# A change to a kernel

A Trainium2 kernel in raw Bass. Each change is traced through the code before it is run; then its result is given, and at the end why.

## The inputs

From the reference program:

~~~python
kernel_name = 'mk_xattn_ffn_d1_seqx_r8_ed7b4d'
~~~

The reference program's inputs, by name, type and shape:

~~~text
x: float32 [2, 512, 128]
ctx_1024: float32 [2, 32, 128]
L0_xattn_Wq: float32 [128, 128]
L0_xattn_bq: float32 [128]
L0_xattn_Wk: float32 [128, 128]
L0_xattn_bk: float32 [128]
L0_xattn_Wv: float32 [128, 128]
L0_xattn_bv: float32 [128]
L0_xattn_Wo: float32 [128, 128]
L0_xattn_bo: float32 [128]
L0_ffn_gate_weight: float32 [32, 128]
L0_ffn_e_score_correction_bias: float32 [32]
L0_ffn_experts_gate_up: float32 [32, 128, 128]
L0_ffn_experts_down: float32 [32, 128, 64]
L0_ffn_shared_gate_w: float32 [128, 128]
L0_ffn_shared_up_w: float32 [128, 128]
L0_ffn_shared_down_w: float32 [128, 128]
~~~

## The kernel

This version passes the check below. Parts that the changes do not touch are left out, as marked.

~~~python
from contextlib import ExitStack
import concourse.bass as bass
from concourse import mybir
F32 = mybir.dt.float32
F32R = mybir.dt.float32r
BF16 = mybir.dt.bfloat16
ALU = mybir.AluOpType
ACT = mybir.ActivationFunctionType
AXIS_X = mybir.AxisListType.X
P = 128
B = 2
SEQ = 512
TPB = SEQ // P
T = B * SEQ
HEADS, HD, KEYS = 16, 8, 32
HPG = P // KEYS
HG = HEADS // HPG
VE_W = HPG * HD + HPG
EXPERTS, GROUPS, TOP_GROUPS, TOP_K = 32, 8, 4, 6
EPG = EXPERTS // GROUPS
ROUTE_SCALE = 2.5
INTER = 64
PAIRS = EXPERTS // 2
W_GU, W_D = 2 * P, P
# ... lines 25 to 51 stand in the diff
W_CUTS = [0, 3, 6, 11, PAIRS + 1]
EPS = 1e-5
SENTINEL = -3.0e38
TAKEN = 3.0e38
SMALL = [("ctx4T", B * P), ("wk", P), ("wq", P), ("bq", 1), ("bk", 1),
         ("wv", P), ("wo", P), ("bv", P), ("bo", P), ("gate", EXPERTS), ("ebias", EXPERTS)]
def columns(names):
    at, where = 0, {}
    for name, n in names:
        where[name] = (at, at + n)
        at += n
    return where, at
SMALL_AT, SMALL_W = columns(SMALL)
SMALL_CUTS = [0, SMALL_AT["wv"][0], SMALL_W]
def xattn_moe(nc, x_tok, small_in, weights_in, route_rows, out_t):
    ctx = ExitStack()
    with ctx:
        def sb(name, shape, dt=F32):
            return ctx.enter_context(nc.sbuf_tensor(name, shape, dt))
        def sem(name):
            return ctx.enter_context(nc.semaphore(name))
        routes = sb("routes", [P, SLOTS * SEQ])
        x, xn, xb, att, y = (routes[:, n * T:(n + 1) * T] for n in range(5))
        probs = routes[:, 5 * T:(5 + HG) * T].rearrange("p (b g s) -> p b g s", b=B, g=HG)
        small = sb("small", [P, SMALL_W])
        raw_w = sb("raw_w", [P, (PAIRS + 1) * W_PAIR])
# ... lines 78 to 81 left out
        warm = sb("warm", [P, SEQ], BF16)
        ident = sb("ident", [P, P])
        head_of_row = sb("head_of_row", [P, HEADS])
# ... lines 85 to 92 stand in the diff
        kblk_lo = sb("kblk_lo", [P, B, HEADS, KEYS], F32R)
        v_rep = sb("v_rep", [P, B, P])
        v_ext = sb("v_ext", [P, B, HG, VE_W])
# ... lines 96 to 117 left out
        gate_hi = sb("gate_hi", [P, EXPERTS], F32R)
        gate_lo = sb("gate_lo", [P, EXPERTS], F32R)
        score_t = sb("score_t", [EXPERTS, T])
        sfc = sb("sfc", [P, B, TPB, EXPERTS])
        g_pad = GROUPS + TOP_GROUPS
        e_pad = EXPERTS + 8 - TOP_K
# ... lines 124 to 128 left out
        e_mark = sb("e_mark", [P, B, TPB, e_pad])
        chosen = sb("chosen", [P, B, TPB, EXPERTS])
        ch_sum = sb("ch_sum", [P, B, TPB])
# ... lines 132 to 141 stand in the diff
        h = [sb(f"h{j}", [P, SEQ]) for j in range(H_BUFS)]
        h_hi = [q_hi[:, j * SEQ:(j + 1) * SEQ] for j in range(2)]
        h_lo = [q_lo[:, j * SEQ:(j + 1) * SEQ] for j in range(2)]
        result = att_t
        def high_weight_at(pair):
            if pair in DVE_HIGH:
                return w_hi_dve_ready, DVE_HIGH.index(pair) + 1
            return w_hi_ready, pair + 1 - len([p for p in DVE_HIGH if p < pair])
        def ring_at(n):
            return W_PAIR + n % RING * SEQ
        def gu(n):
            return raw_w[:, ring_at(n):ring_at(n) + SEQ]
        def split_under(n):
            return (ring_at(n) + SEQ - 1) // W_PAIR + 1
        bank = [ctx.enter_context(nc.psum_tensor(f"bank{i}", [P, SEQ], F32)) for i in range(8)]
# ... lines 157 to 165 left out
        router_bank = [bank[7], bank[7]]
        acc = [bank[0], bank[1]]
        gate_bank = [bank[2], bank[4]]
        up_bank = [bank[6], bank[3]]
        spread_bank = bank[5]
        def per_batch(name):
            return [sem(f"{name}_b{b}") for b in range(B)]
        x_in = per_batch("x_in")
# ... lines 174 to 181 stand in the diff
        ident_set = sem("ident_set")
        heads_set = sem("heads_set")
# ... lines 184 to 193 left out
        w_lo_ready = sem("w_lo_ready")
        gu_pool_ready = sem("gu_pool_ready")
        h_lo_ready = sem("h_lo_ready")
        table = sem("table")
# ... lines 198 to 205 left out
        w_hi_dve_ready = sem("w_hi_dve_ready")
# ... lines 207 to 210 left out
        comb_hi_ready = sem("comb_hi_ready")
        comb_rows_ready = per_batch("comb_rows_ready")
        silu_ready = sem("silu_ready")
        up_read = sem("up_read")
        h_hi_ready = sem("h_hi_ready")
# ... lines 216 to 231 left out
        comb_lo_ready = sem("comb_lo_ready")
        gu_ready = sem("gu_ready")
        h_ready = sem("h_ready")
        last_gu_ready = sem("last_gu_ready")
        kv_done = sem("kv_done")
        xn_t_done = per_batch("xn_t_done")
# ... lines 238 to 241 left out
        av_done = [[sem(f"av_done_b{b}_{half}") for half in range(2)] for b in range(B)]
# ... lines 243 to 247 left out
        comb_rows_done = per_batch("comb_rows_done")
        gate_done = sem("gate_done")
        up_done = sem("up_done")
        spread_done = sem("spread_done")
        down_done = sem("down_done")
        def unit(n):
            return (0, n) if n <= PAIRS else (1, (n - PAIRS) % (PAIRS + 1))
        def routed(n):
# ... lines 256 to 265 stand in the diff
            i = b * TPB + t
            return tensor[:, i * w:(i + 1) * w]
        def row(tensor, b):
            return tensor[:, b * SEQ:(b + 1) * SEQ]
        def stretch(tensor, b, lo, hi):
# ... lines 271 to 278 stand in the diff
            return router_bank[b][:, SEQ // 2:SEQ // 2 + TPB * EXPERTS].rearrange("p (t e) -> p t e", t=TPB)
        def group_marks(b):
            return router_bank[b][:, 0:TPB * GROUPS].rearrange("p (t g) -> p t g", t=TPB)
        def chosen_scale(b):
            return router_bank[b][:, TPB * GROUPS:TPB * GROUPS + TPB]
        def chosen_inverse(b):
            return router_bank[b][:, TPB * GROUPS + TPB:TPB * GROUPS + 2 * TPB]
# ... lines 286 to 289 left out
        def _(sp):
            for n in range(2):
                sp.dma_start(row(x, n), x_tok[:, n * SEQ:(n + 1) * SEQ]).then_inc(x_in[n], 16)
                lo, hi = SMALL_CUTS[n:n + 2]
                sp.dma_start(small[:, lo:hi], small_in[:, lo:hi]).then_inc(small_in_s[n], 16)
            for n, (lo, hi) in enumerate(zip(W_CUTS, W_CUTS[1:])):
                sp.dma_start(raw_w[:, lo * W_PAIR:hi * W_PAIR],
                             weights_in[:, lo * W_PAIR:hi * W_PAIR]).then_inc(w_in[n], 16)
            def rows(b):
# ... lines 299 to 318 stand in the diff
            sp.dma_start(stretch(out_t, 1, 0, 2), stretch(result, 1, 0, 2)).then_inc(out_done, 16)
            sp.wait_ge(out_done, 16 * 3)
        @block.gpsimd
        def _(pool):
            steps = [0]
            def step(ins):
                steps[0] += 1
                ins.then_inc(pool_step, 1)
                pool.wait_ge(pool_step, steps[0])
            nc.gpsimd.memset(eps_col[:], EPS).then_inc(eps_set, 1)
            nc.gpsimd.memset(warm[:], 0.0).then_inc(warm_set, 1)
            step(nc.gpsimd.memset(ident[:], 0.0))
            nc.gpsimd.affine_select(out=ident[:], in_=ident[:], compare_op=ALU.not_equal, fill=1.0, base=0,
                                    pattern=[[-1, P]], channel_multiplier=1).then_inc(ident_set, 1)
            step(nc.gpsimd.memset(head_of_row[:], 1.0))
            step(nc.gpsimd.affine_select(out=head_of_row[:], in_=head_of_row[:], compare_op=ALU.is_ge, fill=0.0,
                                         base=0, pattern=[[-HD, HEADS]], channel_multiplier=1))
            nc.gpsimd.affine_select(out=head_of_row[:], in_=head_of_row[:], compare_op=ALU.is_ge, fill=0.0,
                                    base=HD - 1, pattern=[[HD, HEADS]], channel_multiplier=-1).then_inc(heads_set, 1)
            step(nc.gpsimd.memset(local_head[:], 1.0))
            step(nc.gpsimd.affine_select(out=local_head[:], in_=local_head[:], compare_op=ALU.is_ge, fill=0.0,
                                         base=0, pattern=[[-KEYS, HPG], [0, HD]], channel_multiplier=1))
            step(nc.gpsimd.affine_select(out=local_head[:], in_=local_head[:], compare_op=ALU.is_ge, fill=0.0,
                                         base=KEYS - 1, pattern=[[KEYS, HPG], [0, HD]], channel_multiplier=-1))
            step(nc.gpsimd.memset(neg_pick[:], -1.0))
            nc.gpsimd.affine_select(out=neg_pick_r[:].rearrange("p g (h k) -> p g h k", h=HPG),
                                    in_=neg_pick[:].rearrange("p g (h k) -> p g h k", h=HPG),
                                    compare_op=ALU.is_equal, fill=0.0, base=0,
                                    pattern=[[-HPG, HG], [-1, HPG], [0, KEYS]],
                                    channel_multiplier=1).then_inc(neg_pick_set, 1)
            step(nc.gpsimd.memset(minus_half[:], -0.5))
            nc.gpsimd.memset(smax[:], 0.0).then_inc(smax_set, 1)
            def keys_high(b):
                nc.gpsimd.tensor_tensor(kblk_hi[:, b], keys_of(k_hi, b), head_mask(),
                                        ALU.mult).then_inc(kblk_hi_ready[b], 1)
            def keys_low(b):
                pool.wait_ge(kv_read, 1)
                nc.gpsimd.tensor_tensor(kblk_lo[:, b], keys_of(k_lo, b), head_mask(),
                                        ALU.mult).then_inc(kblk_lo_ready[b], 1)
            def values(b):
                pool.wait_ge(kv_read, 2)
                mask = local_head[:].rearrange("p h d -> p (h d)").unsqueeze(1).broadcast_to([P, HG, HPG * HD])
                nc.gpsimd.tensor_tensor(v_ext[:, b, :, 0:HPG * HD],
                                        v_rep[:, b].rearrange("p (g c) -> p g c", g=HG), mask,
                                        ALU.mult).then_inc(vext_ready[b], 1)
# ... lines 364 to 366 left out
            def with_bias(b):
                pool.wait_ge(small_in_s[1], 16)
                pool.wait_ge(x_in[b], 16)
                nc.gpsimd.tensor_tensor(row(xb, b).rearrange("p (t f) -> p t f", t=TPB),
                                        row(x, b).rearrange("p (t f) -> p t f", t=TPB),
# ... lines 372 to 380 stand in the diff
                pool.wait_ge(var2_ready[b], count)
                nc.gpsimd.tensor_tensor(rstd2[:, v], var_eps[:, v], minus_half[:, lo:hi],
                                        ALU.pow).then_inc(rstd2_ready[b], 1)
            def gated(n):
                pool.wait_ge(silu_ready, n + 1)
# ... lines 386 to 394 stand in the diff
            pool.wait_ge(xn_dve_ready, 2)
            keys_high(0)
# ... lines 397 to 406 left out
                low_weights(pair)
            deviation(0, 0, 2, 1)
# ... lines 409 to 419 stand in the diff
            low_weights(13)
            gated(2)
            low_weights(14)
            for n in range(3, K + 1):
                gated(n)
# ... lines 425 to 429 left out
            for n in range(3, UNITS):
                if n not in RAW_DOWN:
                    low_part(n)
        @block.scalar
        def _(act):
            tables = [0]
            def load_table(func):
                if tables[0]:
                    act.wait_ge(table, tables[0])
                tables[0] += 1
                nc.scalar.activation(act_scratch[:], eps_col[:], func).then_inc(table, 1)
            def deviation(b):
                v = slice(b * TPB, (b + 1) * TPB)
                act.wait_ge(var_ready[b], 1)
                nc.scalar.activation(std[:, v], mv[:, v, 1], ACT.Sqrt, bias=eps_col[:]).then_inc(std_ready[b], 1)
            def normalise(b, tiles):
                act.wait_ge(nmr_ready[b], 1)
                for t in tiles:
                    i = b * TPB + t
                    nc.scalar.activation(tile_of(xn, b, t), tile_of(x, b, t), ACT.Identity, bias=nmr[:, i:i + 1],
                                         scale=rstd[:, i:i + 1]).then_inc(xn_act_ready[b], 1)
            def normalise_again(b, tiles, count):
                act.wait_ge(nmr2_ready[b], count)
                for t in tiles:
                    i = b * TPB + t
                    nc.scalar.activation(tile_of(yn, b, t), tile_of(y, b, t), ACT.Identity, bias=nmr2[:, i:i + 1],
                                         scale=rstd2[:, i:i + 1]).then_inc(yn_ready[b], 1)
            def evacuate(dst, src, wait, n, ready):
                act.wait_ge(wait, n)
                nc.scalar.activation(dst, src, ACT.Copy).then_inc(ready, 1)
# ... lines 460 to 467 left out
            def sigmoid(b):
                act.wait_ge(logits_done[b], 1)
                nc.scalar.activation(row(score_t, b), router_bank[b][0:EXPERTS, :],
                                     ACT.Sigmoid).then_inc(sigmoid_ready[b], 1)
            def high_weights(*pairs):
                for pair in pairs:
# ... lines 474 to 480 stand in the diff
                if n >= 2:
                    act.wait_ge(*gated_at(n - 2))
                nc.scalar.activation(act_g[n % 2][:], gate_bank[n % 2][:], ACT.Silu).then_inc(silu_ready, 1)
            def up_out(n):
                act.wait_ge(up_done, n + 1)
# ... lines 486 to 499 stand in the diff
            load_table(ACT.Sqrt)
            act.wait_ge(kv_done, 1)
            nc.scalar.activation(k_hi[:], k_ps[:, 0:B * KEYS], ACT.Identity, bias=part("bk")).then_inc(k_hi_ready, 1)
            deviation(0)
            normalise(0, (2, 3))
            evacuate(row(xn_hi, 0), xn_bank[0][:], xn_t_done[0], 1, xn_hi_ready[0])
# ... lines 506 to 509 left out
            evacuate(row(xn_hi, 1), xn_bank[1][:], xn_t_done[1], 1, xn_hi_ready[1])
            high_weights(0)
            evacuate(row(smax_t, 0), smax_bank[0][:], smax_t_done[0], 1, smax_t_ready[0])
# ... lines 513 to 516 left out
            evacuate(stretch(att_t, 0, 0, 2), att_bank[0][0][:, 0:2 * P], att_t_done[0], 1, att_t_ready[0])
            high_weights(9)
            evacuate(stretch(att_t, 0, 2, 4), att_bank[0][1][:, 2 * P:4 * P], att_t_done[0], 2, att_t_ready[0])
            evacuate(row(smax_t, 1), smax_bank[1][:], smax_t_done[1], 1, smax_t_ready[1])
# ... lines 521 to 523 left out
            evacuate(stretch(yn_hi, 0, 0, 2), yn_bank[0][0][:, 0:2 * P], yn_t_done[0], 1, yn_hi_ready[0])
            normalise_again(0, (2, 3), 1)
            evacuate(stretch(yn_hi, 0, 2, 4), yn_bank[0][1][:, 2 * P:4 * P], yn_t_done[0], 2, yn_hi_ready[0])
# ... lines 527 to 533 left out
            high_part(0)
# ... lines 535 to 539 left out
            silu(3)
            up_out(3)
# ... lines 542 to 571 stand in the diff
            for half in range(2):
                nc.scalar.activation(stretch(result, 1, 2 * half, 2 * half + 2),
                                     acc[1][:, 2 * half * P:2 * (half + 1) * P],
                                     ACT.Copy).then_inc(result_ready[1 + half], 1)
# ... lines 576 to 578 left out
        def _(dve):
# ... lines 580 to 585 left out
            def step(ins):
                mark(ins)
                settle()
# ... lines 589 to 595 left out
            def reciprocal_deviation(b):
                v = slice(b * TPB, (b + 1) * TPB)
                dve.wait_ge(std_ready[b], 1)
                step(nc.vector.reciprocal(rstd[:, v], std[:, v]))
                nc.vector.scalar_tensor_tensor(nmr[:, v], mv[:, v, 0], -1.0, rstd[:, v], ALU.mult,
                                               ALU.mult).then_inc(nmr_ready[b], 1)
            def normalise(b, tiles):
                for t in tiles:
                    i = b * TPB + t
                    nc.vector.tensor_scalar(tile_of(xn, b, t), tile_of(x, b, t), mv[:, i, 0:1], rstd[:, i:i + 1],
                                            ALU.subtract, ALU.mult).then_inc(xn_dve_ready, 1)
            def low_of(lo, hi, src, hi_ready, count, ready):
                dve.wait_ge(hi_ready, count)
                nc.vector.tensor_tensor(lo, src, hi.bitcast(F32), ALU.subtract).then_inc(ready, 1)
# ... lines 610 to 613 left out
            def high_weights(*pairs):
                for pair in pairs:
# ... lines 616 to 622 stand in the diff
                    dve.wait_ge(smax_set, 1)
                nc.vector.tensor_reduce(out=smax[:, b * TPB + t, 0:HEADS],
                                        in_=bank[6 + t % 2][:].rearrange("p (h k) -> p h k", k=KEYS),
                                        op=ALU.max, axis=AXIS_X).then_inc(smax_ready[b], 1)
            def attended(b, half):
# ... lines 628 to 632 left out
                step(nc.vector.reciprocal(dens, sums[:, :, HPG * HD:VE_W]))
                nc.vector.tensor_tensor(
                    att[:, i * P:(i + 2) * P].rearrange("p (g h d) -> p g h d", h=HPG, d=HD),
                    sums[:, :, 0:HPG * HD].rearrange("p g (h d) -> p g h d", d=HD),
                    dens.unsqueeze(3).broadcast_to([P, 2 * HG, HPG, HD]), ALU.mult).then_inc(att_ready[b], 1)
            def residual(b, lo, hi, count):
                dve.wait_ge(proj_done[b], count)
                dve.wait_ge(xb_ready[b], 1)
                nc.vector.tensor_tensor(stretch(y, b, lo, hi), proj_bank[b][lo // 2][:, lo * P:hi * P],
                                        stretch(xb, b, lo, hi), ALU.add).then_inc(y_ready[b], 1)
                dve.wait_ge(y_ready[b], count)
                mark(moments(y, stats2, mv2, b, lo, hi))
                settle()
                v = slice(b * TPB + lo, b * TPB + hi)
                nc.vector.tensor_scalar(var_eps[:, v], mv2[:, v, 1], EPS, 0.0, ALU.add,
                                        ALU.add).then_inc(var2_ready[b], 1)
            def shift_again(b, lo, hi, count):
                v = slice(b * TPB + lo, b * TPB + hi)
                dve.wait_ge(rstd2_ready[b], count)
                nc.vector.scalar_tensor_tensor(nmr2[:, v], mv2[:, v, 0], -1.0, rstd2[:, v], ALU.mult,
                                               ALU.mult).then_inc(nmr2_ready[b], 1)
            def normalise_again(b, tiles, count):
                dve.wait_ge(rstd2_ready[b], count)
                for t in tiles:
                    i = b * TPB + t
                    nc.vector.tensor_scalar(tile_of(yn, b, t), tile_of(y, b, t), mv2[:, i, 0:1], rstd2[:, i:i + 1],
                                            ALU.subtract, ALU.mult).then_inc(yn_ready[b], 1)
            def route_groups(b):
                dve.wait_ge(score_back[b], 1)
                step(nc.vector.tensor_tensor(sfc[:, b], router_scores(b),
                                             part("ebias").unsqueeze(1).broadcast_to([P, TPB, EXPERTS]), ALU.add))
                step(nc.vector.tensor_reduce(out=g_max[:, b, :, 0:GROUPS],
                                             in_=sfc[:, b].rearrange("p t (g e) -> p t g e", e=EPG),
                                             op=ALU.max, axis=AXIS_X))
                for t in range(TPB):
                    mark(nc.vector.max(g_top[:, b, t], g_max[:, b, t, 0:GROUPS]))
                settle()
                mark(nc.vector.memset(g_top[:, b, :, TOP_GROUPS:8], SENTINEL))
            def mark_groups(b):
                settle()
                for t in range(TPB):
                    mark(nc.vector.match_replace(out=g_mark[:, b, t], in_to_replace=g_top[:, b, t],
                                                 in_values=g_max[:, b, t], imm_value=TAKEN))
                settle()
                step(nc.vector.tensor_scalar(group_marks(b), g_mark[:, b, :, 0:GROUPS], TAKEN, None, ALU.is_equal))
                mark(nc.vector.tensor_tensor(
                    masked[:, b, :, 0:EXPERTS].rearrange("p t (g e) -> p t g e", e=EPG),
                    sfc[:, b].rearrange("p t (g e) -> p t g e", e=EPG),
                    group_marks(b).unsqueeze(3).broadcast_to([P, TPB, GROUPS, EPG]), ALU.mult))
            def route_experts(b):
                settle()
                for t in range(TPB):
                    mark(nc.vector.max(e_top[:, b, t], masked[:, b, t, 0:EXPERTS]))
                settle()
                step(nc.vector.memset(e_top[:, b, :, TOP_K:8], SENTINEL))
                for t in range(TPB):
                    mark(nc.vector.match_replace(out=e_mark[:, b, t], in_to_replace=e_top[:, b, t],
                                                 in_values=masked[:, b, t], imm_value=TAKEN))
            def route_weights(b):
                settle()
                step(nc.vector.scalar_tensor_tensor(chosen[:, b], e_mark[:, b, :, 0:EXPERTS], TAKEN, router_scores(b),
                                                    ALU.is_equal, ALU.mult))
                step(nc.vector.tensor_reduce(out=ch_sum[:, b], in_=chosen[:, b], op=ALU.add, axis=AXIS_X))
                step(nc.vector.tensor_scalar(chosen_scale(b), ch_sum[:, b], 1e-20, 1.0 / ROUTE_SCALE, ALU.add, ALU.mult))
                step(nc.vector.reciprocal(chosen_inverse(b), chosen_scale(b)))
# ... lines 698 to 735 stand in the diff
            step(nc.vector.tensor_copy(wq_hi[:], part("wq")))
            reciprocal_deviation(0)
# ... lines 738 to 754 left out
            step(nc.vector.tensor_copy(gate_hi[:], part("gate")))
# ... lines 756 to 764 left out
            residual(0, 0, 2, 1)
            residual(0, 2, 4, 2)
            normalise_again(0, (0, 1), 1)
# ... lines 768 to 772 left out
            gated(0)
            dve.wait_ge(pads_set, 2)
            route_groups(0)
            mark_groups(0)
            route_experts(0)
# ... lines 778 to 810 stand in the diff
                nc.tensor.matmul(out, lhs_t[0], rhs[0], start=start, stop=False)
                nc.tensor.matmul(out, lhs_t[1], rhs[0], start=False, stop=False)
            def low(out, lhs_t, rhs, stop=True):
                return nc.tensor.matmul(out, lhs_t[0], rhs[1], start=False, stop=stop)
# ... lines 815 to 822 left out
            def query_low(b):
                pe.wait_ge(xn_lo_ready[b], 1)
                low(q_bank[b][:], (wq_hi[:], wq_lo[:]), (row(xn_hi, b), row(xn_lo, b))).then_inc(q_done[b], 1)
            def scores(b, t):
# ... lines 827 to 833 left out
                elif b:
# ... lines 835 to 872 left out
            def head_sums(b, half, g):
# ... lines 874 to 878 left out
                for t in range(2):
                    at = (t * HG + g) * VE_W
# ... lines 881 to 888 left out
            def project(b, lo, hi, count):
                pe.wait_ge(att_t_ready[b], count)
# ... lines 891 to 894 left out
            def turn_yn(b, lo, hi):
                pe.wait_ge(yn_ready[b], hi)
                turn(yn_bank[b][lo // 2], yn, b, lo, hi).then_inc(yn_t_done[b], 1)
            def logits(b):
                pe.wait_ge(small_hi_ready, 2)
                pe.wait_ge(yn_hi_ready[b], 2 - b)
                if b == 0:
                    pe.wait_ge(smax_ready[1], TPB)
                else:
                    pe.wait_ge(comb_rows_ready[0], 1)
                    pe.wait_ge(comb_lo_ready, 1)
                out, lhs_t, rhs = router_bank[b][0:EXPERTS, :], (gate_hi[:], gate_lo[:]), (row(yn_hi, b), row(yn_lo, b))
                high(out, lhs_t, rhs)
                pe.wait_ge(yn_lo_ready[b], 2 - b)
                low(out, lhs_t, rhs).then_inc(logits_done[b], 1)
# ... lines 910 to 914 left out
            def turn_rows(b):
                pe.wait_ge(comb_ready[b], 1)
                for t in range(TPB):
                    last = nc.tensor.transpose(router_bank[b][0:EXPERTS, t * P:(t + 1) * P], comb[:, b, t], ident[:])
                last.then_inc(comb_rows_done[b], 1)
            def inject(b):
                pe.wait_ge(y_ready[b], 2 - b)
                pe.wait_ge(yn_lo_ready[b], 2 - b)
                for t in range(TPB):
                    nc.tensor.matmul(acc[b][:, t * P:(t + 1) * P], tile_of(y, b, t), ident[:],
                                     is_transpose=True, start=t == 0, stop=False)
            def weights_of(pair, cols):
                return (w_hi[pair][:, cols], w_lo[pair][:, cols])
            def gate(n):
                b, pair = unit(n)
# ... lines 930 to 932 left out
                elif n == 1:
                    pe.wait_ge(yn_lo_ready[0], 2)
                else:
                    pe.wait_ge(silu_ready, n - 1)
                if n == PAIRS + 1:
                    pe.wait_ge(yn_lo_ready[1], 1)
                if b == 0:
                    pe.wait_ge(w_lo_ready, pair + 1)
                operands = weights_of(pair, slice(0, P)), (row(yn_hi, b), row(yn_lo, b))
                high(gate_bank[n % 2][:], *operands)
                if n == 0:
                    pe.wait_ge(yn_lo_ready[0], 2)
                low(gate_bank[n % 2][:], *operands).then_inc(gate_done, 1)
            def up(n):
                b, pair = unit(n)
                if n == 0:
                    pe.wait_ge(probs_ready[1], 4)
                elif n == 1:
# ... lines 951 to 958 stand in the diff
            def gate_up(n):
# ... lines 960 to 986 stand in the diff
            pe.wait_ge(warm_set, 1)
            keep_warm(bank[7], WARM)
# ... lines 989 to 994 left out
            turn(xn_bank[0], xn, 0, 0, 2)
            pe.wait_ge(xn_act_ready[0], 2)
            turn(xn_bank[0], xn, 0, 2, 4).then_inc(xn_t_done[0], 1)
# ... lines 998 to 1013 left out
            turn(xn_bank[1], xn, 1, 0, 4).then_inc(xn_t_done[1], 1)
# ... lines 1015 to 1060 left out
            turn_yn(0, 0, 2)
            head_sums(1, 0, 1)
            head_sums(1, 1, 1)
            turn_yn(0, 2, 4)
            logits(0)
# ... lines 1066 to 1075 left out
            down(0)
            gate_up(4)
            gate(5)
            turn_rows(0)
            up(5)
            turn_att(1, 0, 4)
# ... lines 1082 to 1109 stand in the diff
    import concourse.bacc as _bacc
    from concourse import mybir as _mybir
    from concourse.bass_utils import run_bass_kernel_spmd as _run
    a = {k.removeprefix("L0_"): _np.asarray(v) for k, v in inputs.items()}
# ... lines 1114 to 1123 left out
    gu = a["ffn_experts_gate_up"].reshape(PAIRS, 2, 2, INTER, P).transpose(4, 0, 2, 1, 3).reshape(P, PAIRS, W_GU)
    down = a["ffn_experts_down"].transpose(0, 2, 1).reshape(PAIRS, P, P).transpose(1, 0, 2)
    shared = _np.concatenate([a["ffn_shared_gate_w"].T, a["ffn_shared_up_w"].T, a["ffn_shared_down_w"].T], axis=1)
    weights = _np.concatenate([shared, _np.concatenate([gu, down], axis=2).reshape(P, PAIRS * W_PAIR)], axis=1)
    arrays = {
        "x_tok": x_tok,
        "small": _np.concatenate([small[name] for name, _ in SMALL], axis=1),
        "weights": weights,
    }
    arrays = {k: _np.ascontiguousarray(v) for k, v in arrays.items()}
    nc = _bacc.Bacc("TRN2", target_bir_lowering=False, num_devices=1)
    aps = [nc.dram_tensor(f"{k}_dram", v.shape, _mybir.dt.from_np(v.dtype), kind="ExternalInput").ap()
           for k, v in arrays.items()]
    out_t = nc.dram_tensor("out_t_dram", (P, T), _mybir.dt.float32, kind="ExternalOutput").ap()
    route_rows = nc.dram_tensor("route_rows_dram", (EXPERTS, T), _mybir.dt.float32, kind="Internal").ap()
    xattn_moe(nc, *aps, route_rows, out_t)
    r = _run(nc, [{f"{k}_dram": v for k, v in arrays.items()}], core_ids=[0])
    return r.results[0]["out_t_dram"].T.reshape(B, SEQ, P)
~~~

## The check

Each version is built for the chip and then run in the instruction-level simulator with its race detector on. The run must end, and the outputs must be finite and agree with the reference within bounds. A version can fail by a data race, a semaphore race, a deadlock, NaN or inf, wrong values, a read of memory that it has not written, or a refusal by the build. The simulator fills memory that was never written with NaN and refuses most reads of bytes that still belong to an earlier tile. The race detector takes semaphore waits and drains, with what follows from them, as order. Queue order serves between TensorE's matmuls and transposes, except in the row-tile case below; on another engine it does not order a compute instruction's write after an earlier compute instruction's read, whatever the distance. It also counts as data races, when nothing orders them, two engines on one PSUM bank and 32-partition quadrant, reads included; two matmuls from different row tiles of one tiling mode into one bank and quadrant; and two Pool instructions in which different Q7 cores both read or both write the same 16 partitions, the cores being counted from each operand's start partition. A wait on an engine's compute instruction covers its earlier compute instructions. Most reads of SBUF or PSUM bytes last written under another tensor's name are refused, padding included.

## Change 1, to the kernel above

~~~diff
--- before.py
+++ after.py
@@ -25,27 +25,20 @@
 W_PAIR = W_GU + W_D
 UNITS = B * (PAIRS + 1)
 K = 6
-LAG = 7
-NEAR = 5
-FAR = PAIRS - NEAR
-RING = LAG + 2
+DIRECT = K + 1
+LAG = 2
+NEAR = (8, 4)
+FAR = tuple(PAIRS - n for n in NEAR)
+RING = K + 1
 H_BUFS = 3
 DVE_HIGH = (1, 2, 3, 4, 5)
-RAW_DOWN = (PAIRS, UNITS - B, UNITS - 1)
-CATCH_UP = (21, 24, 27, 30)
-def downs_after():
-    table, m = {}, 1
-    for n in range(LAG + 1, UNITS + 2):
-        count = 2 if n in CATCH_UP else 1
-        table[n] = tuple(range(m, m + count))
-        m += count
-    return table
-DOWN_AFTER = downs_after()
-ALL_DONE = [n for n, ms in DOWN_AFTER.items() if PAIRS in ms][0]
+RAW_DOWN = (UNITS - B, UNITS - 1)
+WEIGHTED_AFTER = {7: (2, 3), 8: (4, 5, 6, 7), 9: (8, 9)}
+DOWN_AFTER = {7: (1, 2), 8: (3, 4), 9: (5, 6), 10: (7, 8)}
 def weighted_at(n):
-    if n <= LAG + NEAR:
-        return DOWN_AFTER[n + 1] + (DOWN_AFTER[n + 2] if n == LAG + NEAR else ())
-    return DOWN_AFTER[n + 2]
+    return WEIGHTED_AFTER.get(n, (n,))
+def downs_after(n):
+    return DOWN_AFTER.get(n, (n - LAG,))
 WARM = 9
 SLOTS = 18
 PARTS = 2
@@ -85,8 +78,8 @@
         local_head = sb("local_head", [P, HPG, HD])
         neg_pick = sb("neg_pick", [P, HG, P])
         neg_pick_r = sb("neg_pick_r", [P, HG, P], F32R)
-        pick = sb("pick", [PARTS * EXPERTS, NEAR * P])
-        pick_r = sb("pick_r", [PARTS * EXPERTS, NEAR * P], F32R)
+        pick = xn[0:PARTS * EXPERTS, 0:NEAR[0] * P]
+        pick_r = sb("pick_r", [PARTS * EXPERTS, NEAR[0] * P], F32R)
         k_hi = sb("k_hi", [P, B * KEYS], F32R)
         k_lo = sb("k_lo", [P, B * KEYS])
         kblk_hi = sb("kblk_hi", [P, B, HEADS, KEYS], F32R)
@@ -132,10 +125,8 @@
         comb = sb("comb", [P, B, TPB, EXPERTS])
         comb_t = sb("comb_t", [PARTS * EXPERTS, SEQ], F32R)
         comb_rows = sb("comb_rows", [EXPERTS, T])
-        def split_width(p):
-            return W_GU if p == PAIRS else W_PAIR
-        w_hi = [sb(f"w_hi{p}", [P, split_width(p)], F32R) for p in range(PAIRS + 1)]
-        w_lo = [sb(f"w_lo{p}", [P, split_width(p)], F32R) for p in range(PAIRS + 1)]
+        w_hi = [sb(f"w_hi{p}", [P, W_PAIR], F32R) for p in range(PAIRS + 1)]
+        w_lo = [sb(f"w_lo{p}", [P, W_PAIR], F32R) for p in range(PAIRS + 1)]
         nmr = sb("nmr", [P, B * TPB])
         nmr2 = sb("nmr2", [P, B * TPB])
         act_g = [sb(f"act_g{j}", [P, SEQ]) for j in range(2)]
@@ -174,8 +165,7 @@
         small_in_s = [sem(f"small_in{n}") for n in range(2)]
         w_in = [sem(f"w_in{n}") for n in range(len(W_CUTS) - 1)]
         rows_out = per_batch("rows_out")
-        near_routes_in = [sem(f"near_routes_in{s}") for s in range(FAR)]
-        far_routes_in = [sem(f"far_routes_in{s}") for s in range(PAIRS)]
+        routes_in = [[sem(f"routes_in_b{b}_{i}") for i in range(FAR[b])] for b in range(B)]
         out_done = sem("out_done")
         eps_set = sem("eps_set")
         warm_set = sem("warm_set")
@@ -256,10 +246,11 @@
             return unit(n)[1] > 0
         def ahead(n):
             return 0 < n <= K
+        def spread_out(n):
+            b, pair = unit(n)
+            return 0 < pair <= NEAR[b]
         def gated_at(n):
             return (gu_pool_ready, n) if ahead(n) else (gu_ready, 1 if n == 0 else n - K + 1)
-        def split_index(n):
-            return n if n < PAIRS else n - 1
         def product_of(n):
             return h[n % H_BUFS][:] if routed(n) else gu(n)
         def tile_of(tensor, b, t, w=P):
@@ -271,8 +262,7 @@
             return tensor[:, b * SEQ + lo * P:b * SEQ + hi * P]
         def slot(s):
             return routes[:, s * SEQ:(s + 1) * SEQ]
-        NEAR_SLOTS = [10, 11, 12, 13, 14, 15, 16, 17, 0, 2, 4]
-        FAR_SLOTS = [1, 3, 5, 7, 9, 6, 8] + NEAR_SLOTS[:PAIRS - 7]
+        SLOTS_OF = [list(range(10, 10 + FAR[0])), [1, 3, 5, 7, 9, 6, 8, 0, 2, 4] + list(range(10, FAR[1]))]
         def keys_of(keys, b):
             return keys[:, b * KEYS:(b + 1) * KEYS].bitcast(F32).unsqueeze(1).broadcast_to([P, HEADS, KEYS])
         def router_scores(b):
@@ -299,20 +289,21 @@
                 sp.wait_ge(comb_rows_ready[b], 1)
                 sp.dma_start(row(route_rows, b), row(comb_rows, b)).then_inc(rows_out[b], 16)
                 sp.wait_ge(rows_out[b], 16)
-            def routes_of(b, pair, s, ready):
+            def routes_of(b, i):
+                pair = NEAR[b] + 1 + i
                 for j in range(2):
                     expert = 2 * (pair - 1) + j
-                    sp.dma_start(slot(s)[j * INTER:(j + 1) * INTER, :],
+                    sp.dma_start(slot(SLOTS_OF[b][i])[j * INTER:(j + 1) * INTER, :],
                                  route_rows[expert:expert + 1, b * SEQ:(b + 1) * SEQ].broadcast_to([INTER, SEQ])
-                                 ).then_inc(ready, 16)
+                                 ).then_inc(routes_in[b][i], 16)
             rows(0)
-            for i, s in enumerate(NEAR_SLOTS):
-                routes_of(0, NEAR + 1 + i, s, near_routes_in[i])
+            for i in range(FAR[0]):
+                routes_of(0, i)
             rows(1)
-            for i, s in enumerate(FAR_SLOTS):
-                if s in NEAR_SLOTS:
-                    sp.wait_ge(h_ready, NEAR + 1 + NEAR_SLOTS.index(s))
-                routes_of(1, 1 + i, s, far_routes_in[i])
+            for i, s in enumerate(SLOTS_OF[1]):
+                if s in SLOTS_OF[0]:
+                    sp.wait_ge(h_ready, NEAR[0] + 1 + SLOTS_OF[0].index(s))
+                routes_of(1, i)
             sp.wait_ge(result_ready[0], 1)
             sp.dma_start(row(out_t, 0), row(result, 0)).then_inc(out_done, 16)
             sp.wait_ge(result_ready[1], 1)
@@ -372,9 +363,8 @@
                                         part("bo").unsqueeze(1).broadcast_to([P, TPB, P]),
                                         ALU.add).then_inc(xb_ready[b], 1)
             def low_weights(pair):
-                n = split_width(pair)
                 pool.wait_ge(*high_weight_at(pair))
-                nc.gpsimd.tensor_tensor(w_lo[pair][:], raw_w[:, pair * W_PAIR:pair * W_PAIR + n],
+                nc.gpsimd.tensor_tensor(w_lo[pair][:], raw_w[:, pair * W_PAIR:(pair + 1) * W_PAIR],
                                         w_hi[pair][:].bitcast(F32), ALU.subtract).then_inc(w_lo_ready, 1)
             def deviation(b, lo, hi, count):
                 v = slice(b * TPB + lo, b * TPB + hi)
@@ -386,9 +376,8 @@
                 pool.wait_ge(up_read, n)
                 nc.gpsimd.tensor_tensor(gu(n), gu(n), act_g[n % 2][:], ALU.mult).then_inc(gu_pool_ready, 1)
             def low_part(n):
-                i = split_index(n)
-                pool.wait_ge(h_hi_ready, i + 1)
-                nc.gpsimd.tensor_tensor(h_lo[i % 2], product_of(n), h_hi[i % 2].bitcast(F32),
+                pool.wait_ge(h_hi_ready, n + 1)
+                nc.gpsimd.tensor_tensor(h_lo[n % 2], product_of(n), h_hi[n % 2].bitcast(F32),
                                         ALU.subtract).then_inc(h_lo_ready, 1)
             pool.wait_ge(heads_set, 1)
             pool.wait_ge(k_hi_ready, 1)
@@ -409,11 +398,12 @@
             deviation(0, 2, 4, 2)
             for pair in range(10, 13):
                 low_weights(pair)
-            step(nc.gpsimd.memset(pick[:], 0.0))
-            step(nc.gpsimd.affine_select(out=pick[:], in_=pick[:], compare_op=ALU.not_equal, fill=1.0, base=0,
-                                         pattern=[[-2, NEAR], [-1, 2], [0, INTER]], channel_multiplier=1))
-            nc.gpsimd.affine_select(out=pick_r[:], in_=pick[:], compare_op=ALU.not_equal, fill=1.0, base=-EXPERTS,
-                                    pattern=[[-2, NEAR], [-1, 2], [0, INTER]],
+            pool.wait_ge(xn_t_done[1], 1)
+            step(nc.gpsimd.memset(pick, 0.0))
+            step(nc.gpsimd.affine_select(out=pick, in_=pick, compare_op=ALU.not_equal, fill=1.0, base=0,
+                                         pattern=[[-2, NEAR[0]], [-1, 2], [0, INTER]], channel_multiplier=1))
+            nc.gpsimd.affine_select(out=pick_r[:], in_=pick, compare_op=ALU.not_equal, fill=1.0, base=-EXPERTS,
+                                    pattern=[[-2, NEAR[0]], [-1, 2], [0, INTER]],
                                     channel_multiplier=1).then_inc(pick_set, 1)
             low_part(0)
             gated(1)
@@ -474,7 +464,7 @@
                     if pair in W_CUTS or pair == DVE_HIGH[-1] + 1:
                         act.wait_ge(w_in[[lo <= pair for lo in W_CUTS].index(False) - 1], 16)
                     at = pair * W_PAIR
-                    nc.scalar.activation(w_hi[pair][:], raw_w[:, at:at + split_width(pair)],
+                    nc.scalar.activation(w_hi[pair][:], raw_w[:, at:at + W_PAIR],
                                          ACT.Copy).then_inc(w_hi_ready, 1)
             def silu(n):
                 act.wait_ge(gate_done, n + 1)
@@ -486,14 +476,17 @@
                 act.wait_ge(w_lo_ready, split_under(n))
                 nc.scalar.activation(gu(n), up_bank[n % 2][:], ACT.Copy).then_inc(up_read, 1)
             def high_part(n):
-                i = split_index(n)
                 if routed(n):
                     act.wait_ge(h_ready, n)
                 else:
                     act.wait_ge(*gated_at(n))
-                if i >= 2:
-                    act.wait_ge(down_done, n - 1 if n - 2 not in RAW_DOWN else n - 2)
-                nc.scalar.activation(h_hi[i % 2], product_of(n), ACT.Copy).then_inc(h_hi_ready, 1)
+                if n >= 2:
+                    act.wait_ge(down_done, n - 1)
+                nc.scalar.activation(h_hi[n % 2], product_of(n), ACT.Copy).then_inc(h_hi_ready, 1)
+            def route_high(b):
+                if b:
+                    act.wait_ge(spread_done, NEAR[0])
+                evacuate(comb_t[0:EXPERTS, :], router_bank[b][0:EXPERTS, :], comb_rows_done[b], 1, comb_hi_ready)
             def rows(b):
                 evacuate(row(comb_rows, b), router_bank[b][0:EXPERTS, :], comb_rows_done[b], 1, comb_rows_ready[b])
             act.wait_ge(eps_set, 1)
@@ -542,30 +535,31 @@
             silu(4)
             up_out(4)
             high_weights(15, 16)
-            evacuate(comb_t[0:EXPERTS, :], router_bank[0][0:EXPERTS, :], comb_rows_done[0], 1, comb_hi_ready)
+            route_high(0)
             silu(5)
             up_out(5)
             evacuate(row(att_t, 1), att_bank[1][0][:], att_t_done[1], 1, att_t_ready[1])
-            act.wait_ge(comb_lo_ready, 1)
             rows(0)
             silu(6)
             up_out(6)
-            for n in range(LAG, UNITS):
+            high_part(1)
+            for n in range(DIRECT, UNITS):
+                if n == 9:
+                    normalise_again(1, range(TPB), 1)
                 if n == 10:
-                    normalise_again(1, range(TPB), 1)
-                if n == 11:
                     evacuate(row(yn_hi, 1), yn_bank[1][0][:], yn_t_done[1], 1, yn_hi_ready[1])
-                if n == 13:
+                if n == 12:
                     load_table(ACT.Sigmoid)
                     sigmoid(1)
                     load_table(ACT.Silu)
+                if n == 16:
+                    route_high(1)
+                    rows(1)
                 silu(n)
-                for m in DOWN_AFTER[n + 1]:
+                for m in weighted_at(n):
                     if m not in RAW_DOWN:
                         high_part(m)
-                if n == 19:
-                    rows(1)
-                if n == ALL_DONE + 2:
+                if n == PAIRS + LAG + 1:
                     act.wait_ge(down_done, PAIRS + 1)
                     nc.scalar.activation(row(result, 0), acc[0][:], ACT.Copy).then_inc(result_ready[0], 1)
             act.wait_ge(down_done, UNITS + 1)
@@ -616,7 +610,7 @@
                     if pair in W_CUTS or pair == DVE_HIGH[0]:
                         dve.wait_ge(w_in[[lo <= pair for lo in W_CUTS].index(False) - 1], 16)
                     at = pair * W_PAIR
-                    nc.vector.tensor_copy(w_hi[pair][:], raw_w[:, at:at + split_width(pair)]).then_inc(w_hi_dve_ready, 1)
+                    nc.vector.tensor_copy(w_hi[pair][:], raw_w[:, at:at + W_PAIR]).then_inc(w_hi_dve_ready, 1)
             def score_max(b, t):
                 dve.wait_ge(score_done[b], t + 1)
                 if b == 0 and t == 0:
@@ -698,38 +692,35 @@
                 nc.vector.tensor_tensor(comb[:, b], chosen[:, b],
                                         chosen_inverse(b).unsqueeze(2).broadcast_to([P, TPB, EXPERTS]),
                                         ALU.mult).then_inc(comb_ready[b], 1)
-            def route_low():
-                dve.wait_ge(comb_hi_ready, 1)
-                nc.vector.tensor_tensor(comb_t[EXPERTS:2 * EXPERTS, :], router_bank[0][0:EXPERTS, :],
+            def route_low(b):
+                dve.wait_ge(comb_hi_ready, b + 1)
+                nc.vector.tensor_tensor(comb_t[EXPERTS:2 * EXPERTS, :], router_bank[b][0:EXPERTS, :],
                                         comb_t[0:EXPERTS, :].bitcast(F32), ALU.subtract).then_inc(comb_lo_ready, 1)
             def gated(n):
                 dve.wait_ge(silu_ready, n + 1)
                 dve.wait_ge(up_done, n + 1)
-                if n < RING:
-                    dve.wait_ge(w_lo_ready, split_under(n))
+                out = gu(n) if n == 0 or spread_out(n) else up_bank[n % 2][:]
+                if n == 0:
+                    dve.wait_ge(w_lo_ready, split_under(0))
                 elif n == RING:
                     dve.wait_ge(h_lo_ready, 1)
-                else:
+                elif spread_out(n):
                     dve.wait_ge(h_ready, n - RING)
-                nc.vector.tensor_tensor(gu(n), up_bank[n % 2][:], act_g[n % 2][:], ALU.mult).then_inc(gu_ready, 1)
+                nc.vector.tensor_tensor(out, up_bank[n % 2][:], act_g[n % 2][:], ALU.mult).then_inc(gu_ready, 1)
             def weighted(n):
                 b, pair = unit(n)
                 dve.wait_ge(*gated_at(n))
                 if n > H_BUFS:
-                    if n - H_BUFS in RAW_DOWN:
-                        dve.wait_ge(down_done, n - H_BUFS + 1)
-                    else:
-                        dve.wait_ge(h_lo_ready, split_index(n - H_BUFS) + 1)
-                if b == 0 and pair <= NEAR:
-                    dve.wait_ge(spread_done, n)
+                    dve.wait_ge(h_lo_ready, n - H_BUFS + 1)
+                if spread_out(n):
+                    dve.wait_ge(spread_done, b * NEAR[0] + pair)
                     route = spread_bank[:]
-                elif b == 0:
-                    dve.wait_ge(near_routes_in[pair - NEAR - 1], 2 * 16)
-                    route = slot(NEAR_SLOTS[pair - NEAR - 1])
                 else:
-                    dve.wait_ge(far_routes_in[pair - 1], 2 * 16)
-                    route = slot(FAR_SLOTS[pair - 1])
-                nc.vector.tensor_tensor(h[n % H_BUFS][:], route, gu(n), ALU.mult).then_inc(h_ready, 1)
+                    i = pair - NEAR[b] - 1
+                    dve.wait_ge(routes_in[b][i], 2 * 16)
+                    route = slot(SLOTS_OF[b][i])
+                product = gu(n) if spread_out(n) else up_bank[n % 2][:]
+                nc.vector.tensor_tensor(h[n % H_BUFS][:], product, route, ALU.mult).then_inc(h_ready, 1)
             dve.wait_ge(x_in[0], 16)
             moments(x, stats, mv, 0).then_inc(var_ready[0], 1)
             dve.wait_ge(small_in_s[0], 16)
@@ -778,33 +769,34 @@
             route_weights(0)
             attended(1, 0)
             attended(1, 1)
-            route_low()
-            for n in range(LAG, UNITS):
+            route_low(0)
+            weighted(1)
+            for n in range(DIRECT, UNITS - 1):
+                if n == 8:
+                    residual(1, 0, 4, 1)
                 if n == 9:
-                    residual(1, 0, 4, 1)
-                if n == 10:
                     shift_again(1, 0, 4, 1)
-                if n == 12:
+                if n == 11:
                     low_of(row(yn_lo, 1), row(yn_hi, 1), yn_bank[1][0][:], yn_hi_ready[1], 1, yn_lo_ready[1])
+                gated(n)
                 for m in weighted_at(n):
                     weighted(m)
-                if n < UNITS - 1:
-                    gated(n)
+                if n == 13:
+                    route_groups(1)
+                    mark_groups(1)
                 if n == 14:
-                    route_groups(1)
-                if n == 15:
-                    mark_groups(1)
+                    route_experts(1)
+                    route_weights(1)
                 if n == 16:
-                    route_experts(1)
-                if n == 17:
-                    route_weights(1)
-            dve.wait_ge(silu_ready, UNITS)
-            dve.wait_ge(up_done, UNITS)
-            dve.wait_ge(h_ready, UNITS - 1 - RING)
+                    route_low(1)
+            n = UNITS - 1
+            dve.wait_ge(silu_ready, n + 1)
+            dve.wait_ge(up_done, n + 1)
+            dve.wait_ge(h_lo_ready, n - H_BUFS + 1)
             for half in range(2):
                 cols = slice(half * 2 * P, (half + 1) * 2 * P)
-                nc.vector.tensor_tensor(gu(UNITS - 1)[:, cols], up_bank[(UNITS - 1) % 2][:, cols],
-                                        act_g[(UNITS - 1) % 2][:, cols], ALU.mult).then_inc(last_gu_ready, 1)
+                nc.vector.tensor_tensor(h[n % H_BUFS][:, cols], up_bank[n % 2][:, cols], act_g[n % 2][:, cols],
+                                        ALU.mult).then_inc(last_gu_ready, 1)
         @block.tensor
         def _(pe):
             def high(out, lhs_t, rhs, start=True):
@@ -951,8 +943,10 @@
                     pe.wait_ge(probs_ready[1], 3)
                 elif ahead(n - 2):
                     pe.wait_ge(up_read, n - 2)
+                elif n == 2 or spread_out(n - 2):
+                    pe.wait_ge(*gated_at(n - 2))
                 else:
-                    pe.wait_ge(*gated_at(n - 2))
+                    pe.wait_ge(h_ready, n - 2)
                 operands = weights_of(pair, slice(P, 2 * P)), (row(yn_hi, b), row(yn_lo, b))
                 high(up_bank[n % 2][:], *operands)
                 low(up_bank[n % 2][:], *operands).then_inc(up_done, 1)
@@ -960,27 +954,28 @@
                 gate(n)
                 up(n)
             def spread(n):
+                b, pair = unit(n)
                 if n == 1:
                     pe.wait_ge(pick_set, 1)
                     pe.wait_ge(att_ready[1], 2)
-                    pe.wait_ge(comb_lo_ready, 1)
                 else:
-                    pe.wait_ge(h_ready, n - 1)
-                nc.tensor.matmul(spread_bank[:], pick_r[:, (n - 1) * P:n * P], comb_t[:],
+                    pe.wait_ge(h_ready, n - 1 if pair > 1 else NEAR[0])
+                if pair == 1:
+                    pe.wait_ge(comb_lo_ready, b + 1)
+                nc.tensor.matmul(spread_bank[:], pick_r[:, (pair - 1) * P:pair * P], comb_t[:],
                                  start=True, stop=True).then_inc(spread_done, 1)
             def down(n):
                 b, pair = unit(n)
                 if n in RAW_DOWN:
                     pe.wait_ge(h_ready, n)
                     nc.tensor.matmul(acc[b][:], raw_w[:, pair * W_PAIR + W_GU:(pair + 1) * W_PAIR], h[n % H_BUFS][:],
-                                     start=False, stop=n == PAIRS).then_inc(down_done, 1)
+                                     start=False, stop=False).then_inc(down_done, 1)
                     return
-                i = split_index(n)
-                operands = weights_of(pair, slice(W_GU, W_PAIR)), (h_hi[i % 2], h_lo[i % 2])
-                pe.wait_ge(h_hi_ready, i + 1)
+                operands = weights_of(pair, slice(W_GU, W_PAIR)), (h_hi[n % 2], h_lo[n % 2])
+                pe.wait_ge(h_hi_ready, n + 1)
                 high(acc[b][:], *operands, start=False)
-                pe.wait_ge(h_lo_ready, i + 1)
-                low(acc[b][:], *operands, stop=False).then_inc(down_done, 1)
+                pe.wait_ge(h_lo_ready, n + 1)
+                low(acc[b][:], *operands, stop=n == PAIRS).then_inc(down_done, 1)
             def keep_warm(where, n):
                 for _ in range(n):
                     nc.tensor.matmul(where[:], warm[:, 0:P], warm[:], start=True, stop=True)
@@ -1082,28 +1077,36 @@
             gate_up(6)
             spread(1)
             project(1, 0, 4, 1)
-            for n in range(LAG, UNITS):
-                if LAG < n < LAG + NEAR:
-                    spread(n - LAG + 1)
+            for n in range(DIRECT, UNITS):
+                if n == 10:
+                    turn_yn(1, 0, 4)
                 if n == 11:
-                    turn_yn(1, 0, 4)
+                    logits(1)
                 if n == 12:
-                    logits(1)
-                if n == 13:
                     inject(1)
-                if n == 14:
                     turn_scores(1)
-                if n == 19:
+                if n == 15:
                     turn_rows(1)
+                if n > PAIRS and spread_out(n):
+                    spread(n)
                 gate_up(n)
-                for m in DOWN_AFTER.get(n, ()):
+                if n == 7:
+                    spread(2)
+                for m in downs_after(n):
                     down(m)
-            down(UNITS - B - 1)
+                    if n == 7:
+                        spread(m + 2)
+                    elif n == 8:
+                        spread(m + 2)
+                if n == 8:
+                    spread(7)
+                if n == 9:
+                    spread(8)
             down(UNITS - B)
             for half in range(2):
                 cols = slice(half * 2 * P, (half + 1) * 2 * P)
                 pe.wait_ge(last_gu_ready, half + 1)
-                nc.tensor.matmul(acc[1][:, cols], raw_w[:, W_GU:W_PAIR], gu(UNITS - 1)[:, cols],
+                nc.tensor.matmul(acc[1][:, cols], raw_w[:, W_GU:W_PAIR], h[(UNITS - 1) % H_BUFS][:, cols],
                                  start=False, stop=half == 1).then_inc(down_done, 1)
 def kernel(**inputs):
     import numpy as _np
~~~

### Trace

**Step 1. Hunks, in order.**
- Constants: RING 9→7, LAG 2, NEAR (8,4), FAR (8,12), RAW_DOWN (32,33), new down and weight tables.
- `pick` moves into `xn`; `pick_r` grows to 1024 columns.
- The last `w_hi`/`w_lo` widen to 384 columns.
- `routes_in` replaces two semaphore lists; `SLOTS_OF` replaces the slot lists; the SP loop follows.
- Pool: `low_weights`, `low_part` indices, and a wait on `xn_t_done[1]` before `pick`.
- Scalar: `high_part` counts; new `route_high(b)`; `act.wait_ge(comb_lo_ready, 1)` before `rows(0)` removed; loop reordered; `route_high(1)` and `rows(1)` at n == 16.
- Vector: `route_low(b)`; `gated` may write `up_bank`; `weighted` may read it; loop reordered; tail product goes into `h`.
- TensorE: `up` waits, `spread` for both batches, `down` indices, loop order, tail operand.

**Step 2. Space and the `pick` alias.** Per partition, `pick` gives back 2560 bytes, `pick_r` takes 1536 more, and the two widened weights take 1024 more. The net is zero. `pick = xn[0:64, 0:1024]` fills `xn` exactly. Does anything still read `xn`? The transposes of batch 0 precede those of batch 1 on TensorE, and `pool.wait_ge(xn_t_done[1], 1)` covers both. Slots 2 and 3 later receive batch 1 routes, but only after `rows(1)`, whose chain passes `spread_done` 8 and therefore `pick_set`. The alias is closed.

**Step 3. Ring.** `ring_at` spans columns 384 to 3968. Raw weights kept for the tail are columns 256 to 384 (pair 0) and 6144 onward (pair 16, unit 32), both outside it. Slot 0 is reused by `gated(7)`, which waits `h_lo_ready` 1, so `low_part(0)`, and `high_part(0)` before it, are done. `gated(8)` waits `h_ready` 1, which covers the read of `gu(1)`. `gated(17)` writes slot 3 after `h_ready` 10. Closed.

**Step 4. Does the early loop deadlock?** Before the loop, `spread(1)` feeds `weighted(1)` and then `high_part(1)`.
- n=7: TensorE runs `gate_up(7)`, `spread(2)` (`h_ready` 1), `down(1)`, `spread(3)` (`h_ready` 2), `down(2)`, `spread(4)` (`h_ready` 3). Vector runs `gated(7)`, `weighted(2)`, `weighted(3)`. `high_part(3)` needs `down_done` 2, which is `down(1)`.
- n=8: `weighted(4..7)` need `spread_done` 4..7 and `h_lo_ready` 2..5. `high_part(7)` needs `down_done` 6, hence `down(5)`, which TensorE issues after `gate_up(9)`. `up(9)` waits `gu_ready` 2, met by `gated(7)`; `gate(9)` waits `silu_ready` 8. No cycle.
- n=9: `spread(8)` follows `down(6)` and waits `h_ready` 7; `weighted(8)` follows it. `high_part(9)` needs `down(7)`, issued after `gate_up(10)`, which depends on nothing later.

The Pool lines holding `low_part(1)`, `low_part(2)` and the batch 1 deviation are left out. Apart from those, no cycle shows.

**Step 5. Product kept in PSUM.** `gated(9)` writes `up_bank[1]` in place, and `weighted(9)` waits `gu_ready` 4 (units 0, 7, 8, 9). `up(11)` then waits `h_ready` 9. The inputs are one PSUM and one SBUF tensor, within the Trainium skill's limit of one PSUM tensor input per VectorE instruction, and the write is fp32. Closed.

**Step 6. Batch 1 routing.** `turn_scores(1)` at n=12 serves Vector's `route_groups(1)` at n=13; `route_weights(1)` at n=14 serves `turn_rows(1)` at n=15. `route_high(1)` waits `spread_done` 8 before overwriting `comb_t`. `spread(17)` waits `comb_lo_ready` 2 and `h_ready` 8. The counts agree.

**Step 7. The removed wait: who reads bank 7 together?** `router_bank = [bank[7], bank[7]]`. `route_low(0)` on Vector reads `router_bank[b][0:EXPERTS, :]`, bank 7, partitions 0–31, after `comb_hi_ready` 1. `rows(0)` on Scalar reads the same 32 partitions of the same bank after `comb_rows_done[0]` 1. The removed `act.wait_ge(comb_lo_ready, 1)` made the Scalar read follow the Vector read.

Is another order left? Scalar's sequence is `route_high(0)`, `silu(5)`, `up_out(5)`, the `att_t` evacuation on `att_t_done[1]`, and `rows(0)`. Vector's is `attended(1, 0)`, `attended(1, 1)`, `route_low(0)`. The evacuation can follow at most from `att_ready[1]`, which Vector raises before `route_low(0)`, so it says nothing about that read ending. In the other direction `comb_hi_ready` 1 is raised by `route_high(0)`, before `rows(0)`. In the printed lines `comb_lo_ready` is now awaited only by TensorE, in `spread` and `logits(1)`; neither stands in Scalar's path to `rows(0)`.

**Step 8. Batch 1 repeats it, more tightly.** At n == 16 Scalar issues `route_high(1)` and directly `rows(1)`; the latter calls `evacuate(..., comb_rows_done[b], 1, ...)`, met already since `route_high(1)` used the same wait. Vector's `route_low(1)` starts on `comb_hi_ready` 2, the moment `route_high(1)` ends, exactly when `rows(1)` may run. Both read bank 7, partitions 0–31. No printed line holds either back. The Trainium skill states that ScalarE read with VectorE read on one bank and quadrant raises `PSUM_COLLISION`, whether or not the bytes are the same; the check counts reads too.

**Step 9. Remaining places.** The tail writes `h[0]` after `h_lo_ready` 31, which is `low_part(30)`, the last reader of that buffer. `down(32)` reads `h[2]` after `h_ready` 32. The result for batch 0 at n=19 waits `down_done` 17, and `down(16)` is issued at n=18. In the SP loop, reused slots 10 to 17 wait `h_ready` 9 to 16, each matching its reader. Which banks `yn_bank[1]` and `proj_bank[1]` are is left out; `inject(1)` still waits `yn_lo_ready[1]` 1.

**Step 10. Weighing.** The schedule, buffers and counts hold where printed. The fault is the unordered Scalar and Vector reads of bank 7, quadrant 0: `rows(0)` against `route_low(0)` first, then `rows(1)` against `route_low(1)`. Nothing orders either pair on any schedule, so a PSUM bank conflict reported as a data race is forecast.

Verdict before the run: it fails with a data race (chance of passing: 4 in 100).

### Result

The version failed with a data race.

~~~text
PsumBankConflict: PSUM bank conflict (core 0): DVE READ(bank7) and the earlier Activation READ(bank7) both use PSUM bank 7, partitions 0-31, and nothing orders them: the earlier instruction is Activation instruction #61 and engine DVE is only synchronized with Activation instructions through #57.
Prior Instruction I-412 : ACT Activation wait:S[comb_rows_done_b0]>=1 out=[dt.float32@comb_rows_set:[[1024, 32], [1, 512]]] in=[dt.float32@bank7_set:[[512, 32], [1, 512]], 0, 1, 0] func=ActivationFunctionType.Copy  update:S[comb_rows_ready_b0]++1
Current Instruction I-788 : DVE TensorTensor wait:S[comb_hi_ready]>=1 out=[dt.float32r@comb_t_set+16384:[[512, 32], [1, 512]]] in=[dt.float32@bank7_set:[[512, 32], [1, 512]], dt.float32@comb_t_set:[[512, 32], [1, 512]]] op=AluOpType.subtract  update:S[comb_lo_ready]++1
~~~

## Trying a fix

Steps 7 and 8 found it: Activation #61, `I-412`, is `rows(0)`, and DVE `I-788` is `route_low(0)`; synchronization through #57 stops short of #61. Each `rows(b)` needs `comb_lo_ready` at `b + 1`, with `rows(1)` after `silu(16)`, since `route_low(1)` follows `gated(16)`.

~~~diff
--- before.py
+++ after.py
@@ -489,4 +489,5 @@
                 evacuate(comb_t[0:EXPERTS, :], router_bank[b][0:EXPERTS, :], comb_rows_done[b], 1, comb_hi_ready)
             def rows(b):
+                act.wait_ge(comb_lo_ready, b + 1)
                 evacuate(row(comb_rows, b), router_bank[b][0:EXPERTS, :], comb_rows_done[b], 1, comb_rows_ready[b])
             act.wait_ge(eps_set, 1)
@@ -555,9 +556,10 @@
                 if n == 16:
                     route_high(1)
-                    rows(1)
                 silu(n)
                 for m in weighted_at(n):
                     if m not in RAW_DOWN:
                         high_part(m)
+                if n == 16:
+                    rows(1)
                 if n == PAIRS + LAG + 1:
                     act.wait_ge(down_done, PAIRS + 1)
~~~

Both Scalar reads now follow the Vector reads of bank 7. The new risk is deadlock. `rows(1)` comes after `silu(16)` and `high_part(16)`, so `gated(16)`, `weighted(16)` and `route_low(1)` can finish first. Batch 1 needs its first DMA route only at unit 21. No space is added. A fault in left-out lines that the first one hid remains possible, but the printed counts agree, so a pass is likely. Chance of passing: 86 in 100.

The patched version passed the check.

The pass confirms that a wait on `comb_lo_ready` 1 cures the `rows(0)` pair; the patched version was not run on a chip. Step 7 alone found the reported pair; step 8 named another pair. "Each `rows(b)` needs" is false for batch 1: `gated(16)` waits `silu_ready` 17, and `silu(16)` followed `rows(1)`, so that pair was ordered. The batch 1 wait reverses a sound order, and the move serves only that wait. It gives up an earlier issue of batch 1's `rows(1)`.

## Why change 1 failed

The PSUM page of the Trainium skill gives the deciding rule: a ScalarE read and a VectorE read of one bank and quadrant at once raise `PSUM_COLLISION`, and the reads mostly return wrong data. On trn2 the data read is at risk whenever the two overlap. Before the change, `act.wait_ge(comb_lo_ready, 1)` ahead of `rows(0)` kept them apart; the change deleted it.

The trace in hindsight. The trace's forecast was right; step 7 decided it.

Step 8, "No printed line holds either back", is false, and so is its claim that `route_low(1)` starts the moment `route_high(1)` ends. Vector issues `gated(16)` first, and its wait on `silu_ready` 17 covers `rows(1)`. Step 10's "Nothing orders either pair" falls with it for batch 1 alone; it holds for `rows(0)` and `route_low(0)`. The patched version orders batch 1 the other way, by `comb_lo_ready` 2.

Step 9, "reused slots 10 to 17 wait `h_ready` 9 to 16": `range(10, FAR[1])` with 12 reuses only 10 and 11, waiting 9 and 10.

Step 3, "6144 onward", is loose: pair 16's raw columns start there and lie outside the ring, but the tail reads only columns 6400 to 6528.

Step 2, "fills `xn` exactly", holds for the columns only: `pick` takes 64 of 128 partitions.

Step 4 left Pool lines open; the patched version's pass shows no deadlock there.

To carry over. When a wait before a PSUM access is removed, look for another engine's read or write of that bank and quadrant and for an order between the two. Before calling a like pair unordered, follow the waits of the instructions issued ahead of each access.
